# A change to a kernel

A Trainium2 kernel in Tile for eight cores. Each change is traced through the code before it is run; then its result is given, and at the end why.

## The inputs

From the reference program:

~~~python
kernel_name = 'mk_seq_postln_d1_jaxref_r4_94e149'
~~~

The reference program's inputs, by name, type and shape, before any split over the cores:

~~~text
L0_attn_x: bfloat16 [16, 1024, 256]
L0_attn_qW: bfloat16 [4, 64, 64]
L0_attn_qb: bfloat16 [4, 64]
L0_attn_kW: bfloat16 [4, 64, 64]
L0_attn_kb: bfloat16 [4, 64]
L0_attn_vW: bfloat16 [4, 64, 64]
L0_attn_vb: bfloat16 [4, 64]
L0_attn_oW: bfloat16 [4, 64, 64]
L0_attn_ob: bfloat16 [4, 64]
L0_attn_J: bfloat16 [256]
L0_ffn_router_w: bfloat16 [16, 256]
L0_ffn_correction_bias: bfloat16 [16]
L0_ffn_gate_w: bfloat16 [16, 256, 64]
L0_ffn_up_w: bfloat16 [16, 256, 64]
L0_ffn_down_w: bfloat16 [16, 64, 256]
L0_ffn_shared_gate_w: bfloat16 [512, 256]
L0_ffn_shared_up_w: bfloat16 [512, 256]
L0_ffn_shared_down_w: bfloat16 [256, 512]
~~~

## The kernel

This version passes the check below.

~~~python
import math
import numpy as np
import ml_dtypes
import concourse.bass as bass
import concourse.tile as tile
from concourse import mybir
BF = mybir.dt.bfloat16
F32 = mybir.dt.float32
I32 = mybir.dt.int32
AF = mybir.ActivationFunctionType
OP = mybir.AluOpType
AX = mybir.AxisListType
T = 1024
NB = 2
D = 256
def input_shard_spec():
    return {"L0_attn_x": (("core_a", "core_b", "hbm"), None, None)}
def _constants():
    f = np.zeros((128, 128 * (1 + 8 + 8 + 16) + 128), np.float32)
    ident = np.eye(128, dtype=np.float32)
    ns = np.zeros((128, 8, 128), np.float32)
    rb = np.zeros((128, 8, 128), np.float32)
    for i in range(8):
        for c in range(4):
            for d in range(16):
                ns[32 * c + d, i, 16 * i + d] = 1
                rb[16 * i + d, i, 32 * c + d] = 1
    ss = np.zeros((128, 4, 32), np.float32)
    sb = np.zeros((128, 4, 4, 128), np.float32)
    for g in range(4):
        for j in range(4):
            ss[32 * j + 16, g, 4 * g + j] = 1
            ss[32 * j + 16, g, 16 + 4 * g + j] = 1
            for q in range(4):
                sb[32 * q + 4 * g + j, q, g, 32 * j : 32 * j + 32] = 1
    return (
        np.concatenate(
            [ident, ns.reshape(128, -1), rb.reshape(128, -1), ss.reshape(128, -1), sb.reshape(128, -1)],
            axis=1,
        ).astype(ml_dtypes.bfloat16),
        ident,
    )
MIX = [[0, 1, 2, 3], [5, 0, 3, 6], [6, 7, 0, 1], [7, 2, 5, 0]]
BSIGN = np.array([[1, 1, 1, 1], [-1, 1, -1, 1], [-1, 1, 1, -1], [-1, -1, 1, 1]], np.float32)
def kernel(tc: tile.TileContext, ins: dict, outs: list) -> None:
    nc = tc.nc
    I = {k.replace("L0_", ""): v for k, v in ins.items()}
    x_in = I["attn_x"]
    out = outs[0]
    cb_np, id_np = _constants()
    cb_dram = nc.inline_tensor(cb_np, name="const_bf")
    id_dram = nc.inline_tensor(id_np, name="const_id")
    sg_dram = nc.inline_tensor(BSIGN, name="const_sign")
    from contextlib import ExitStack
    with ExitStack() as es:
        P1 = es.enter_context(tc.sbuf_pool(name="p1", bufs=1))
        P2 = es.enter_context(tc.sbuf_pool(name="p2", bufs=2))
        PP = es.enter_context(tc.sbuf_pool(name="pp", bufs=17))
        PB = es.enter_context(tc.tile_pool(name="big", bufs=3, space=bass.MemoryType.PSUM))
        PM = es.enter_context(tc.tile_pool(name="misc", bufs=2, space=bass.MemoryType.PSUM))
        DR = es.enter_context(tc.tile_pool(name="dram", bufs=2, space=bass.MemoryType.DRAM))
        def big():
            return PB.tile([128, 2, 512], F32, name="big")
        def misc():
            return PM.tile([128, 512], F32, name="misc")
        xtok = P1.tile([128, NB, 8, D], BF, name="xtok")
        def load_x(b, hf, eng):
            eng.dma_start(
                out=xtok[:, b, 4 * hf : 4 * hf + 4, :],
                in_=x_in[b, 512 * hf : 512 * hf + 512, :].rearrange("(n p) c -> p n c", p=128),
            )
        wst = {}
        for m in ("k", "q", "v"):
            wst[m] = P1.tile([128, 8, 64], BF, name="wst_" + m)
        bst = P1.tile([4, 4, 64], BF, name="bst")
        sgn = P1.tile([4, 4], F32, name="sgn")
        const = P1.tile([128, cb_np.shape[1]], BF, name="const")
        identf = P1.tile([128, 128], F32, name="identf")
        def load_w(m, hf, eng):
            eng.dma_start(
                out=wst[m][64 * hf : 64 * hf + 64, 0:4, :],
                in_=I["attn_%sW" % m][:, :, :].rearrange("w d o -> d w o"),
            )
        load_x(0, 0, nc.sync)
        load_w("k", 0, nc.scalar)
        load_w("k", 1, nc.scalar)
        nc.sync.dma_start(out=const[:, 0:128], in_=cb_dram[:, 0:128])
        load_x(0, 1, nc.sync)
        load_w("q", 0, nc.scalar)
        load_w("q", 1, nc.scalar)
        for n, m in enumerate("qkvo"):
            nc.sync.dma_start(out=bst[:, n, :], in_=I["attn_%sb" % m][:, :])
        nc.scalar.dma_start(out=sgn[:], in_=sg_dram[:, :])
        nc.sync.dma_start(out=const[:, 128:2176], in_=cb_dram[:, 128:2176])
        load_w("v", 0, nc.scalar)
        load_w("v", 1, nc.scalar)
        nc.sync.dma_start(out=const[:, 2176:], in_=cb_dram[:, 2176:])
        nc.sync.dma_start(out=identf[:], in_=id_dram[:, :])
        load_x(1, 0, nc.sync)
        load_x(1, 1, nc.sync)
        epsc = P1.tile([128, 1], F32, name="epsc")
        nc.vector.memset(epsc[:], 1e-6)
        ident = const[:, 0:128]
        o_ = 128
        NSEL = const[:, o_ : o_ + 1024].rearrange("p (i m) -> p i m", i=8)
        o_ += 1024
        RBC = const[:, o_ : o_ + 1024].rearrange("p (i m) -> p i m", i=8)
        o_ += 1024
        SSEL = const[:, o_ : o_ + 128].rearrange("p (g m) -> p g m", g=4)
        o_ += 128
        SBC = const[:, o_ : o_ + 2048].rearrange("p (q g m) -> p q g m", q=4, g=4)
        wq = P1.tile([128, 2, 4, 4, 32], BF, name="wq")
        wk = P1.tile([128, 2, 4, 4, 32], BF, name="wk")
        wv = P1.tile([128, 2, 4, 64], BF, name="wv")
        nc.gpsimd.memset(wk[:], 0.0)
        nc.gpsimd.memset(wq[:], 0.0)
        bl = P1.tile([4, 2, 4, 4, 32], BF, name="bl")
        nc.vector.memset(bl[:], 0.0)
        ones4 = P1.tile([4, 128], BF, name="ones4")
        nc.vector.memset(ones4[:], 1.0)
        V = [P1.tile([128, 8, 288], BF, name="V%d" % b) for b in range(NB)]
        def build(m, dst, engs):
            nc.vector.tensor_scalar_mul(wst[m][:, 4:8, :], wst[m][:, 0:4, :], -1.0)
            n = 0
            for ci in range(4):
                h0 = 64 * (ci % 2)
                kc = ci // 2
                for co in range(4):
                    src = wst[m][h0 : h0 + 64, MIX[ci][co], :]
                    if m != "v":
                        s = src.rearrange("p (g d) -> p g d", g=4)
                        d = dst[h0 : h0 + 64, kc, :, co, 0:16]
                    else:
                        s = src
                        d = dst[h0 : h0 + 64, kc, co, :]
                    e = engs[n % len(engs)]
                    n += 1
                    if e is nc.scalar:
                        e.copy(d, s)
                    else:
                        e.tensor_copy(d, s)
        build("k", wk, [nc.vector, nc.scalar, nc.gpsimd])
        build("q", wq, [nc.vector, nc.scalar, nc.gpsimd])
        for b in range(NB):
            nc.gpsimd.memset(V[b][:], 1.0)
        for co in range(4):
            nc.vector.tensor_scalar_mul(
                bl[:, :, :, co, 0:16],
                bst[:, 0:2, :].rearrange("p m (g d) -> p m g d", g=4),
                sgn[:, co : co + 1],
            )
        pb_ = misc()
        for m in range(2):
            for g in range(4):
                nc.tensor.matmul(
                    pb_[:, 4 * m + g : 4 * m + g + 1],
                    lhsT=bl[:, m, g, :, :].rearrange("p c d -> p (c d)"),
                    rhs=ones4[:, 0:1],
                    start=True,
                    stop=True,
                )
        bcol = P1.tile([128, 8], F32, name="bcol")
        nc.vector.tensor_copy(bcol[:], pb_[:, 0:8])
        blr = P1.tile([4, 2, 4, 64], BF, name="blr")
        for co in range(4):
            nc.vector.tensor_scalar_mul(blr[:, :, co, :], bst[:, 2:4, :], sgn[:, co : co + 1])
        pr_ = misc()
        nc.tensor.matmul(
            pr_[:], lhsT=ones4[:], rhs=blr[:].rearrange("p m c o -> p (m c o)"), start=True, stop=True
        )
        brow = P1.tile([128, 2, 256], F32, name="brow")
        nc.vector.tensor_copy(brow[:], pr_[:].rearrange("p (m o) -> p m o", m=2))
        xT = [P1.tile([128, 2, T], BF, name="xT%d" % b) for b in range(NB)]
        KT = [P1.tile([128, 4, T], BF, name="KT%d" % b) for b in range(NB)]
        QT = [P1.tile([128, 4, T], BF, name="QT%d" % b) for b in range(NB)]
        def xpose(b, hf, head):
            t = misc()
            tb = t[:].bitcast(BF).rearrange("p (k n) -> p k n", k=2)
            for i in range(4):
                for kc in range(2):
                    nc.tensor.transpose(
                        tb[:, kc, 128 * i : 128 * i + 128],
                        xtok[:, b, 4 * hf + i, 128 * kc : 128 * kc + 128],
                        ident,
                    )
            nc.vector.tensor_copy(xT[b][:, :, 512 * hf : 512 * hf + 512], tb)
        class Norm:
            pass
        def combo(st, i):
            g = 2 * st.gp + i // 4
            return g, "kq"[(i // 2) % 2], i % 2
        def norm_begin(b, gp, head):
            st = Norm()
            st.b, st.gp, st.head = b, gp, head
            st.qb = P1.tile([128, 8, 512], BF, name="qb")
            st.sq = P1.tile([128, 8, 512], BF, name="sq")
            return st
        def norm_proj(st, i):
            t = big()[:, 0, :] if st.head else misc()[:]
            g, m, blk = combo(st, i)
            w = wk if m == "k" else wq
            for kc in range(2):
                nc.tensor.matmul(
                    t,
                    lhsT=w[:, kc, g, :, :].rearrange("p c d -> p (c d)"),
                    rhs=xT[st.b][:, kc, 512 * blk : 512 * blk + 512],
                    start=(kc == 0),
                    stop=(kc == 1),
                )
            mi = 1 if m == "k" else 0
            col = bcol[:, 4 * mi + g : 4 * mi + g + 1]
            qv = st.qb[:, i, :]
            sv = st.sq[:, i, :]
            if st.head:
                nc.scalar.activation(qv, t, AF.Identity, bias=col)
                nc.vector.tensor_tensor(sv, qv, qv, op=OP.mult)
            else:
                nc.vector.tensor_scalar_add(qv, t, col)
                nc.gpsimd.tensor_tensor(sv, qv, qv, op=OP.mult)
        def newton(y, v, iters, pool, tag, last=None):
            sh = list(v.shape)
            vh = pool.tile(sh, F32, name=tag + "_vh")
            t = pool.tile(sh, F32, name=tag + "_t")
            nc.vector.tensor_scalar(
                y.bitcast(I32), v.bitcast(I32), -0.5, 1597463007.0, op0=OP.mult, op1=OP.add
            )
            nc.vector.tensor_scalar_mul(vh[:], v, -0.5)
            for k in range(iters):
                nc.vector.tensor_tensor(t[:], y, y, op=OP.mult)
                nc.vector.tensor_tensor(t[:], t[:], vh[:], op=OP.mult)
                dst = last if (last is not None and k == iters - 1) else y
                nc.vector.scalar_tensor_tensor(dst, t[:], 1.5, y, op0=OP.add, op1=OP.mult)
        def norm_sum(st):
            n2 = misc()
            for i in range(8):
                nc.tensor.matmul(n2[:], lhsT=NSEL[:, i, :], rhs=st.sq[:, i, :], start=(i == 0), stop=(i == 7))
            st.n2 = n2
            if st.head:
                norm_act(st)
        def norm_act(st):
            y = P1.tile([128, 512], F32, name="ny")
            st.r = P1.tile([128, 512], BF, name="nr")
            nc.scalar.activation(y[:], st.n2[:], AF.Ln, bias=epsc[:])
            nc.scalar.activation(st.r[:], y[:], AF.Exp, scale=-0.5)
        def norm_mul(st, i):
            t = big()[:, 0, :] if st.head else misc()[:]
            nc.tensor.matmul(t, lhsT=RBC[:, i, :], rhs=st.r[:], start=True, stop=True)
            g, m, blk = combo(st, i)
            dst = KT[st.b] if m == "k" else QT[st.b]
            nc.vector.tensor_tensor(dst[:, g, 512 * blk : 512 * blk + 512], st.qb[:, i, :], t, op=OP.mult)
        def vproj(b, pr):
            t = misc()
            for h in range(2):
                st = 2 * pr + h
                for kc in range(2):
                    nc.tensor.matmul(
                        t[:, 256 * h : 256 * h + 256],
                        lhsT=xT[b][:, kc, 128 * st : 128 * st + 128],
                        rhs=wv[:, kc, :, :].rearrange("p c o -> p (c o)"),
                        start=(kc == 0),
                        stop=(kc == 1),
                    )
            for h in range(2):
                st = 2 * pr + h
                nc.vector.tensor_tensor(
                    V[b][:, st, 0:272].rearrange("p (h d) -> p h d", d=17)[:, :, 0:16],
                    t[:, 256 * h : 256 * h + 256].rearrange("p (h d) -> p h d", d=16),
                    brow[:, 0, :].rearrange("p (h d) -> p h d", d=16),
                    op=OP.add,
                )
        def norm_pieces(b, gp, head):
            ps = []
            box = {}
            def beg():
                box["s"] = norm_begin(b, gp, head)
                norm_proj(box["s"], 0)
            ps.append((beg, 0.53, 0))
            for i in range(1, 8):
                ps.append((lambda i=i: norm_proj(box["s"], i), 0.53, 0 if i < 7 else 2))
            ps.append((lambda: norm_sum(box["s"]), 2.1, 1 if not head else 1))
            if not head:
                ps.append((lambda: norm_act(box["s"]), 0.0, 1))
            for i in range(8):
                ps.append((lambda i=i: norm_mul(box["s"], i), 0.27, 0))
            return ps
        def v_pieces(b):
            return [(lambda pr=pr: vproj(b, pr), 0.53, 0) for pr in range(4)]
        xpose(0, 0, True)
        xpose(0, 1, True)
        for p in norm_pieces(0, 0, True):
            p[0]()
        build("v", wv, [nc.gpsimd])
        early = v_pieces(0) + norm_pieces(0, 1, False)
        def proj_b1():
            return (
                [(lambda: xpose(1, 0, False), 0.6, 0), (lambda: xpose(1, 1, False), 0.6, 1)]
                + norm_pieces(1, 0, False)
                + v_pieces(1)
                + norm_pieces(1, 1, False)
            )
        wo = P1.tile([128, 4, 256], BF, name="wo")
        wg = P1.tile([128, 2, 1536], BF, name="wg")
        wu = P1.tile([128, 2, 1536], BF, name="wu")
        wd = P1.tile([128, 12, 256], BF, name="wd")
        rw = P1.tile([128, 2, 16], BF, name="rw")
        cbias = P1.tile([128, 16], F32, name="cbias")
        def late_weights():
            ps = []
            def loads():
                nc.gpsimd.memset(wo[:], 0.0)
                ost = P1.tile([16, 4, 8, 64], BF, name="ost", tag="qb")
                for g in range(4):
                    nc.sync.dma_start(
                        out=ost[:, g, 0:4, :],
                        in_=I["attn_oW"][:, 16 * g : 16 * g + 16, :].rearrange("w d o -> d w o"),
                    )
                for kc in range(2):
                    for w, nm in ((wg, "gate"), (wu, "up")):
                        nc.sync.dma_start(
                            out=w[:, kc, 0:1024].rearrange("p (e h) -> p e h", e=16),
                            in_=I["ffn_%s_w" % nm][:, 128 * kc : 128 * kc + 128, :].rearrange("e p h -> p e h"),
                        )
                nc.sync.dma_start(
                    out=wd[:, 0:8, :],
                    in_=I["ffn_down_w"][:, :, :].rearrange("(k e) h c -> (e h) k c", e=2),
                )
                return ost
            box = {}
            def p0():
                box["ost"] = loads()
                sst = P1.tile([128, 3, 4, 256], BF, name="sst", tag="sq")
                nc.sync.dma_start(
                    out=sst[:, 0], in_=I["ffn_shared_gate_w"][:, :].rearrange("(n p) c -> p n c", p=128)
                )
                nc.sync.dma_start(
                    out=sst[:, 1], in_=I["ffn_shared_up_w"][:, :].rearrange("(n p) c -> p n c", p=128)
                )
                nc.sync.dma_start(
                    out=sst[:, 2].rearrange("p a c -> p (a c)").rearrange("p (n s) -> p n s", n=2),
                    in_=I["ffn_shared_down_w"][:, :].rearrange("(n p) s -> p n s", p=128),
                )
                rst = P1.tile([16, 256], BF, name="rst")
                nc.sync.dma_start(out=rst[:], in_=I["ffn_router_w"][:, :])
                cst = P1.tile([128, 16], BF, name="cst")
                nc.sync.dma_start(
                    out=cst[:], in_=I["ffn_correction_bias"][:].unsqueeze(0).partition_broadcast(128)
                    if False
                    else bass_bcast(I["ffn_correction_bias"], 128, 16)
                )
                box.update(sst=sst, rst=rst, cst=cst)
            ps.append((p0, 0.0, 4))
            def p1():
                ost = box["ost"]
                nc.gpsimd.tensor_scalar(ost[:, :, 4:8, :], ost[:, :, 0:4, :], -1.0, 0.0, op0=OP.mult, op1=OP.add)
                for ci in range(4):
                    for co in range(4):
                        nc.gpsimd.tensor_copy(
                            wo[32 * ci : 32 * ci + 16, :, 64 * co : 64 * co + 64], ost[:, :, MIX[ci][co], :]
                        )
                nc.gpsimd.tensor_copy(cbias[:], box["cst"][:])
            ps.append((p1, 0.0, 0))
            def tr(which, half):
                sst = box["sst"]
                t = misc()
                tb = t[:].bitcast(BF)
                if which < 2:
                    dst = (wg, wu)[which]
                    for kc in range(2):
                        for i in range(2):
                            n = 2 * half + i
                            nc.tensor.transpose(
                                tb[:, 256 * kc + 128 * i : 256 * kc + 128 * i + 128],
                                sst[:, which, n, 128 * kc : 128 * kc + 128],
                                ident,
                            )
                    nc.vector.tensor_copy(
                        dst[:, :, 1024 + 256 * half : 1024 + 256 * half + 256],
                        tb[:, 0:512].rearrange("p (k n) -> p k n", k=2),
                    )
                else:
                    src = sst[:, 2].rearrange("p a c -> p (a c)").rearrange("p (n s) -> p n s", n=2)
                    for i in range(2):
                        ch = 2 * half + i
                        for n in range(2):
                            nc.tensor.transpose(
                                tb[:, 256 * i + 128 * n : 256 * i + 128 * n + 128],
                                src[:, n, 128 * ch : 128 * ch + 128],
                                ident,
                            )
                    nc.vector.tensor_scalar_mul(
                        wd[:, 8 + 2 * half : 10 + 2 * half, :],
                        tb[:, 0:512].rearrange("p (k n) -> p k n", k=2),
                        0.5,
                    )
            for which in range(3):
                for half in range(2):
                    ps.append((lambda which=which, half=half: tr(which, half), 0.35, 0))
            def rt():
                t = misc()
                tb = t[:].bitcast(BF)
                for kc in range(2):
                    nc.tensor.transpose(
                        tb[:, 16 * kc : 16 * kc + 16], box["rst"][:, 128 * kc : 128 * kc + 128], ident[0:16, 0:16]
                    )
                nc.vector.tensor_copy(rw[:], tb[:, 0:32].rearrange("p (k e) -> p k e", k=2))
            ps.append((rt, 0.2, 0))
            return ps
        def bass_bcast(h, p, n):
            a = h[:]
            return bass.AP(tensor=a.tensor, offset=a.offset, ap=[[0, p], [1, n]])
        class Blk:
            pass
        def attn_units(b, t0, TB):
            nsc = 512 // TB
            U = 8 // nsc
            B = Blk()
            B.b, B.t0, B.TB = b, t0, TB
            B.P = {}
            B.O = P2.tile([128, 4, TB], BF, name="O")
            def scores(g, u):
                tl = [big(), big()]
                for s in range(nsc):
                    sc = nsc * u + s
                    for j in range(4):
                        nc.tensor.matmul(
                            tl[j // 2][:, j % 2, s * TB : (s + 1) * TB],
                            lhsT=KT[b][32 * j : 32 * j + 32, g, 128 * sc : 128 * sc + 128],
                            rhs=QT[b][32 * j : 32 * j + 32, g, t0 : t0 + TB],
                            start=True,
                            stop=True,
                        )
                return tl
            def exps(g, u, tl):
                for k in range(2):
                    p = PP.tile([128, 2, 512], BF, name="P")
                    nc.scalar.activation(p[:], tl[k][:], AF.Exp, scale=0.25)
                    B.P[(g, u, k)] = p
            def burst(g):
                av = misc()
                for sc in range(8):
                    u, s = sc // nsc, sc % nsc
                    for j in range(4):
                        h = 4 * j + g
                        nc.tensor.matmul(
                            av[32 * j : 32 * j + 32, 0:TB],
                            lhsT=V[b][:, sc, 17 * h : 17 * h + 32],
                            rhs=B.P[(g, u, j // 2)][:, j % 2, s * TB : (s + 1) * TB],
                            start=(sc == 0),
                            stop=(sc == 7),
                        )
                nc.vector.tensor_copy(B.O[:, g, :], av[:, 0:TB])
            B.units = [(g, u) for g in range(4) for u in range(U)]
            B.U = U
            B.scores, B.exps, B.burst = scores, exps, burst
            return B
        def post_pieces(B):
            b, t0, TB = B.b, B.t0, B.TB
            nq = TB // 128
            ps = []
            S = Blk()
            def sums():
                cs = misc()
                for q in range(nq):
                    for g in range(4):
                        nc.tensor.matmul(
                            cs[32 * q : 32 * q + 32, 0:128],
                            lhsT=SSEL[:, g, :],
                            rhs=B.O[:, g, 128 * q : 128 * q + 128],
                            start=(g == 0),
                            stop=(g == 3),
                        )
                S.rc = rcs[B.no % 2]
                with nc.allow_low_precision(reason="softmax denominators, used in bf16"):
                    nc.vector.reciprocal(S.rc[0 : 32 * nq, :], cs[0 : 32 * nq, 0:128])
                S.On = P1.tile([128, 4, TB], BF, name="On")
            ps.append((sums, 0.5, 1))
            def bc(gs):
                t = misc()
                for n, g in enumerate(gs):
                    for q in range(nq):
                        nc.tensor.matmul(
                            t[:, TB * n + 128 * q : TB * n + 128 * q + 128],
                            lhsT=SBC[:, q, g, :],
                            rhs=S.rc[:, :],
                            start=True,
                            stop=True,
                        )
                nc.vector.tensor_tensor(
                    S.On[:, gs[0] : gs[-1] + 1, :],
                    B.O[:, gs[0] : gs[-1] + 1, :],
                    t[:, 0 : TB * len(gs)].rearrange("p (g n) -> p g n", g=len(gs)),
                    op=OP.mult,
                )
            per = 512 // TB
            for g0 in range(0, 4, per):
                ps.append((lambda g0=g0: bc(list(range(g0, min(4, g0 + per)))), 0.3, 0 if g0 + per < 4 else 2))
            def ln_stats(y, mv, i):
                st = P2.tile([128, 6], F32, name="bst6")
                nc.vector.bn_stats(st[:], y)
                nc.vector.bn_aggr(mv[:, i, :], st[:])
            def ln_rstd(mv, n, tag):
                v = P2.tile([128, n], F32, name=tag + "v")
                y = P2.tile([128, n], F32, name=tag + "y")
                nc.vector.tensor_scalar_add(v[:], mv[:, 0:n, 1], 1e-5)
                newton(y[:], v[:], 3, P2, tag)
                return y
            def oproj(pr):
                if pr == 0:
                    S.y = P1.tile([128, nq, 256], F32, name="y1")
                    S.mv = P2.tile([128, 4, 2], F32, name="mv1")
                n = min(2, nq)
                t = misc()
                for i in range(n):
                    tt = 2 * pr + i
                    xt = (t0 // 128) + tt
                    xb = P2.tile([128, 256], F32, name="xb")
                    nc.gpsimd.tensor_tensor(xb[:], xtok[:, b, xt, :], brow[:, 1, :], op=OP.add)
                    for g in range(4):
                        nc.tensor.matmul(
                            t[:, 256 * i : 256 * i + 256],
                            lhsT=S.On[:, g, 128 * tt : 128 * tt + 128],
                            rhs=wo[:, g, :],
                            start=(g == 0),
                            stop=(g == 3),
                        )
                    nc.vector.tensor_tensor(S.y[:, tt, :], t[:, 256 * i : 256 * i + 256], xb[:], op=OP.add)
                    ln_stats(S.y[:, tt, :], S.mv, tt)
            for pr in range(max(1, nq // 2)):
                ps.append((lambda pr=pr: oproj(pr), 1.05, 0))
            def ln1():
                S.x1 = P2.tile([128, nq, 256], F32, name="x1")
                r = ln_rstd(S.mv, nq, "l1")
                for tt in range(nq):
                    nc.vector.tensor_scalar(
                        S.x1[:, tt, :], S.y[:, tt, :], S.mv[:, tt, 0:1], r[:, tt : tt + 1],
                        op0=OP.subtract, op1=OP.mult,
                    )
            ps.append((ln1, 0.0, 3))
            FB = min(256, TB)
            for f in range(TB // FB):
                ps += ffn_pieces(S, b, t0 + f * FB, f * FB // 128, FB, ln_stats, ln_rstd)
            return ps
        blk_no = [0]
        def ffn_pieces(S, b, t0, tt0, FB, ln_stats, ln_rstd):
            nt = FB // 128
            nch = 512 // FB
            F = Blk()
            ps = []
            def xt():
                t = misc()
                for kc in range(2):
                    for i in range(nt):
                        nc.tensor.transpose(
                            t[:, FB * kc + 128 * i : FB * kc + 128 * i + 128],
                            S.x1[:, tt0 + i, 128 * kc : 128 * kc + 128],
                            identf[:],
                        )
                F.xb = P2.tile([128, 2, FB], BF, name="x1Tb")
                F.xl = P1.tile([128, 2, FB], BF, name="x1Tl")
                tv = t[:, 0 : 2 * FB].rearrange("p (k n) -> p k n", k=2)
                nc.vector.tensor_copy(F.xb[:], tv)
                nc.vector.tensor_tensor(F.xl[:], tv, F.xb[:], op=OP.subtract)
                F.h = P2.tile([128, 12, FB], BF, name="h")
            ps.append((xt, 0.6, 2))
            def router():
                n = nt
                t = misc()
                for i in range(n):
                    for z in range(4):
                        nc.tensor.matmul(
                            t[:, 16 * i : 16 * i + 16],
                            lhsT=(F.xb if z < 2 else F.xl)[:, z % 2, 128 * i : 128 * i + 128],
                            rhs=rw[:, z % 2, :],
                            start=(z == 0),
                            stop=(z == 3),
                        )
                F.rt = t
            def router_act():
                n = nt
                t = F.rt
                R = lambda nm, sh: P1.tile([128] + sh, F32, name="r_" + nm)
                G = nc.vector
                s = P2.tile([128, n, 16], F32, name="r_s")
                F.s = s
                sb = R("sb", [n, 16])
                nc.scalar.activation(s[:].rearrange("p n e -> p (n e)"), t[:, 0 : 16 * n], AF.Exp, scale=-1.0)
                G.tensor_scalar_add(s[:], s[:], 1.0)
                G.reciprocal(s[:], s[:])
                G.tensor_tensor(sb[:], s[:], cbias[:].unsqueeze(1).to_broadcast([128, n, 16]), op=OP.add)
                q = sb[:].rearrange("p n (g e) -> p (n g) e", g=4)
                mx = R("mx", [4 * n, 2])
                sm = R("sm", [4 * n, 2])
                gs = R("gs", [4 * n])
                g2 = R("g2", [4 * n])
                G.tensor_tensor(mx[:], q[:, :, 0:2], q[:, :, 2:4], op=OP.max)
                G.tensor_tensor(sm[:], q[:, :, 0:2], q[:, :, 2:4], op=OP.add)
                G.tensor_tensor(gs[:], mx[:, :, 0], mx[:, :, 1], op=OP.add)
                G.tensor_tensor(g2[:], sm[:, :, 0], sm[:, :, 1], op=OP.max)
                G.tensor_tensor(gs[:], gs[:], g2[:], op=OP.max)
                gt = R("gt", [n, 4, 4])
                eq = R("eq", [n, 4, 4])
                gv = gs[:].rearrange("p (n g) -> p n g", g=4)
                other = gv.unsqueeze(2).to_broadcast([128, n, 4, 4])
                mine = gv.unsqueeze(3).to_broadcast([128, n, 4, 4])
                G.tensor_tensor(gt[:], other, mine, op=OP.is_gt)
                G.tensor_tensor(eq[:], other, mine, op=OP.is_equal)
                G.tensor_tensor(eq[:], eq[:], tri[:].unsqueeze(1).to_broadcast([128, n, 4, 4]), op=OP.mult)
                G.tensor_tensor(gt[:], gt[:], eq[:], op=OP.add)
                rk = R("rk", [n, 4])
                G.reduce_sum(rk[:], gt[:], axis=AX.X)
                G.tensor_scalar(rk[:], rk[:], 1.5, -1e30, op0=OP.is_gt, op1=OP.mult)
                mk = R("mk", [n, 16])
                G.tensor_tensor(
                    mk[:].rearrange("p n (g e) -> p n g e", g=4),
                    sb[:].rearrange("p n (g e) -> p n g e", g=4),
                    rk[:].unsqueeze(3).to_broadcast([128, n, 4, 4]),
                    op=OP.add,
                )
                t8 = R("t8", [n, 8])
                rep = R("rep", [n, 16])
                for i in range(n):
                    G.max(t8[:, i, :], mk[:, i, :])
                G.tensor_copy(t8[:, :, 4:8], t8[:, :, 0:4])
                for i in range(n):
                    G.match_replace(rep[:, i, :], t8[:, i, :], mk[:, i, :], 1e30)
                G.tensor_tensor(rep[:], rep[:], mk[:], op=OP.not_equal)
                G.tensor_tensor(s[:], s[:], rep[:], op=OP.mult)
                ws = R("ws", [n])
                G.reduce_sum(ws[:], s[:], axis=AX.X)
                G.tensor_scalar_add(ws[:], ws[:], 1e-20)
                G.reciprocal(ws[:], ws[:])
                G.tensor_scalar_mul(ws[:], ws[:], 0.5)
                G.tensor_tensor(s[:], s[:], ws[:].unsqueeze(2).to_broadcast([128, n, 16]), op=OP.mult)
            def combine():
                n = nt
                s = F.s
                G = nc.vector
                t2 = misc()
                for i in range(n):
                    nc.tensor.transpose(t2[0:16, 128 * i : 128 * i + 128], s[:, i, :], identf[:])
                ct = P2.tile([16, FB], BF, name="ct")
                G.tensor_copy(ct[:], t2[0:16, 0:FB])
                cd = DR.tile([16, 256], BF, name="cd")
                nc.sync.dma_start(out=cd[:, 0:FB], in_=ct[:])
                F.cb = P2.tile([128, 8, FB], BF, name="cb")
                a = cd[:, 0:FB]
                for e1 in range(2):
                    nc.sync.dma_start(
                        out=F.cb[64 * e1 : 64 * e1 + 64, :, :],
                        in_=bass.AP(
                            tensor=a.tensor, offset=a.offset + 256 * e1, ap=[[0, 64], [512, 8], [1, FB]]
                        ),
                    )
            def chunk_pe(c0):
                t = big()
                for half, w in ((0, wg), (1, wu)):
                    for i in range(nch):
                        c = c0 + i
                        for kc in range(2):
                            nc.tensor.matmul(
                                t[:, half, FB * i : FB * i + FB],
                                lhsT=w[:, kc, 128 * c : 128 * c + 128],
                                rhs=F.xb[:, kc, :],
                                start=(kc == 0),
                                stop=(kc == 1),
                            )
                F.t = t
            def chunk_act(c0):
                t = F.t
                th = P2.tile([128, 512], F32, name="th")
                a = P2.tile([128, 512], F32, name="a")
                nc.scalar.activation(th[:], t[:, 0, :], AF.Tanh, scale=0.5)
                nc.vector.scalar_tensor_tensor(a[:], th[:], 1.0, t[:, 0, :], op0=OP.add, op1=OP.mult)
                hv = F.h[:, c0 : c0 + nch, :].rearrange("p c n -> p (c n)")
                nc.vector.tensor_tensor(hv, a[:], t[:, 1, :], op=OP.mult)
            def scale(c0):
                hv = F.h[:, c0 : c0 + nch, :].rearrange("p c n -> p (c n)")
                nc.gpsimd.tensor_tensor(
                    hv, hv, F.cb[:, c0 : c0 + nch, :].rearrange("p c n -> p (c n)"), op=OP.mult
                )
            order = list(range(8, 12, nch)) + list(range(0, 8, nch))
            ps.append((router, 0.3, 1))
            ps.append((router_act, 0.0, 0))
            for n_, c0 in enumerate(order):
                ps.append((lambda c0=c0: chunk_pe(c0), 1.15, 1))
                ps.append((lambda c0=c0: chunk_act(c0), 0.0, 0))
                if n_ == min(3, len(order) - 1):
                    ps.append((combine, 0.3, 0))
            for c0 in range(0, 8, nch):
                ps.append((lambda c0=c0: scale(c0), 0.0, 0 if c0 + nch < 8 else 2))
            def down(i, part):
                if i == 0 and part == 0:
                    F.y = P1.tile([128, 2, 256], F32, name="y2")
                    F.mv = P2.tile([128, 2, 2], F32, name="mv2")
                if part == 0:
                    F.dt = misc()
                t = F.dt
                ch = list(range(8, 12)) + list(range(8))
                for n in range(6 * part, 6 * part + 6):
                    nc.tensor.matmul(
                        t[:, 0:256],
                        lhsT=F.h[:, ch[n], 128 * i : 128 * i + 128],
                        rhs=wd[:, ch[n], :],
                        start=(n == 0),
                        stop=(n == 11),
                    )
                if part == 1:
                    nc.vector.tensor_tensor(F.y[:, i, :], t[:, 0:256], S.x1[:, tt0 + i, :], op=OP.add)
                    ln_stats(F.y[:, i, :], F.mv, i)
            for i in range(nt):
                for part in range(2):
                    ps.append((lambda i=i, part=part: down(i, part), 0.8, 0))
            def fin():
                r = ln_rstd(F.mv, nt, "l2")
                o = P2.tile([128, nt, 256], BF, name="o")
                for i in range(nt):
                    nc.vector.tensor_scalar(
                        o[:, i, :], F.y[:, i, :], F.mv[:, i, 0:1], r[:, i : i + 1],
                        op0=OP.subtract, op1=OP.mult,
                    )
                every = DR.tile([128, 8, nt * 256], BF, name="every")
                with tc.collective(replica_groups=[list(range(8))], shared_outs=[every[:]], sems=1) as cc:
                    (recv,) = cc.sems
                    inc = cc.remote_dma_broadcast_einops(
                        every[:], o[:].rearrange("p n c -> p (n c)"), remote_sem=recv, repeat="R p f -> S p R f"
                    )
                    cc.wait_inc(recv, 16, acquire=[every[:]])
                dst = out[:, :, :].rearrange("(r b) t c -> b r t c", b=2)[b]
                for i in range(nt):
                    nc.sync.dma_start(
                        out=dst[:, t0 + 128 * i : t0 + 128 * i + 128, :].rearrange("r p c -> p r c"),
                        in_=every[:].rearrange("p r (n c) -> p r n c", n=nt)[:, :, i, :],
                    )
            ps.append((fin, 0.0, 0))
            return ps
        rcs = [P1.tile([128, 128], BF, name="rc%d" % i) for i in range(2)]
        for t_ in rcs:
            nc.gpsimd.memset(t_[:], 1.0)
        tri = P1.tile([128, 4, 4], F32, name="tri")
        nc.gpsimd.memset(tri[:], 0.0)
        for i in range(1, 4):
            nc.gpsimd.memset(tri[:, i, 0:i], 1.0)
        blocks = [(b, t0, 256) for b in range(NB) for t0 in range(0, T, 256)]
        steps = []
        for no, (b, t0, TB) in enumerate(blocks):
            B = attn_units(b, t0, TB)
            B.no = no
            steps += [(B, g, u) for (g, u) in B.units]
        late = late_weights()
        chains = [[0, early]]
        slow = [14, proj_b1()]
        bursts = []
        slow_end = next(k for k, st in enumerate(steps) if st[0].b == 1) - 3
        def run(now, budget):
            for due, fn in list(bursts):
                if now >= due:
                    fn()
                    budget -= 1.2
                    bursts.remove((due, fn))
            for ch in chains:
                while ch[1] and ch[0] <= now and (ch[1][0][1] <= budget or budget >= 1.3):
                    fn, cost, gap = ch[1].pop(0)
                    fn()
                    budget -= cost
                    ch[0] = now + gap
            while chains and not chains[0][1]:
                chains.pop(0)
            return budget
        with tc.manual_schedule(engines={mybir.EngineType.PE, mybir.EngineType.Activation}):
            nxt = steps[0][0].scores(*steps[0][1:])
            for k, (B, g, u) in enumerate(steps):
                cur = nxt
                if k + 1 < len(steps):
                    n = steps[k + 1]
                    if n[2] == 0 and n[1] == 2 and n[0].no == 0:
                        while early:
                            early.pop(0)[0]()
                        chains.append([k, late])
                    if n[0].b == 1 and steps[k][0].b == 0:
                        while slow[1]:
                            slow[1].pop(0)[0]()
                    nxt = n[0].scores(*n[1:])
                B.exps(g, u, cur)
                if u == B.U - 1:
                    def go(B=B, g=g):
                        B.burst(g)
                        if g == 3:
                            while late:
                                late.pop(0)[0]()
                            chains.append([0, post_pieces(B)])
                            chains[-1][0] = k + 1
                    bursts.append((k + 2, go))
                left = run(k, 1.35)
                while not late and slow[1] and slow[0] <= k and (left > 0.3 or len(slow[1]) > 1.5 * (slow_end - k)):
                    fn, cost, gap = slow[1].pop(0)
                    fn()
                    left -= cost
                    slow[0] = k + gap
            k += 1
            while bursts or any(c[1] for c in chains):
                run(k, 100.0)
                k += 1
~~~

## The check

Each version is built for the chip and then run in the instruction-level simulator with its race detector on. The run must end, and the outputs must be finite and agree with the reference within bounds. A version can fail by a data race, a semaphore race, a deadlock, NaN or inf, wrong values, a read of memory that it has not written, or a refusal by the build. The simulator fills memory that was never written with NaN and refuses most reads of bytes that still belong to an earlier tile. Tile gives a tile its slot at its first write; tiles of one tag take their slots in the order in which the code first writes them, while other ready work may be reordered; a deadlock over slots is found when the kernel is built.

## Change 1, to the kernel above

~~~diff
--- before.py
+++ after.py
@@ -67,7 +67,7 @@
         def load_x(b, hf, eng):
             eng.dma_start(
                 out=xtok[:, b, 4 * hf : 4 * hf + 4, :],
-                in_=x_in[b, 512 * hf : 512 * hf + 512, :].rearrange("(n p) c -> p n c", p=128),
+                in_=x_in[b, :, :].rearrange("(p n) c -> p n c", n=8)[:, 4 * hf : 4 * hf + 4, :],
             )
         wst = {}
         for m in ("k", "q", "v"):
@@ -216,7 +216,7 @@
                 nc.vector.tensor_tensor(sv, qv, qv, op=OP.mult)
             else:
                 nc.vector.tensor_scalar_add(qv, t, col)
-                nc.gpsimd.tensor_tensor(sv, qv, qv, op=OP.mult)
+                (nc.vector if st.b == 0 else nc.gpsimd).tensor_tensor(sv, qv, qv, op=OP.mult)
         def newton(y, v, iters, pool, tag, last=None):
             sh = list(v.shape)
             vh = pool.tile(sh, F32, name=tag + "_vh")
@@ -277,9 +277,11 @@
             ps.append((beg, 0.53, 0))
             for i in range(1, 8):
                 ps.append((lambda i=i: norm_proj(box["s"], i), 0.53, 0 if i < 7 else 2))
-            ps.append((lambda: norm_sum(box["s"]), 2.1, 1 if not head else 1))
-            if not head:
-                ps.append((lambda: norm_act(box["s"]), 0.0, 1))
+            def nsum():
+                norm_sum(box["s"])
+                if not head:
+                    acts.append(lambda: norm_act(box["s"]))
+            ps.append((nsum, 1.6, 2))
             for i in range(8):
                 ps.append((lambda i=i: norm_mul(box["s"], i), 0.27, 0))
             return ps
@@ -410,6 +412,10 @@
             return bass.AP(tensor=a.tensor, offset=a.offset, ap=[[0, p], [1, n]])
         class Blk:
             pass
+        acts = []
+        def flush_acts():
+            while acts:
+                acts.pop(0)()
         def attn_units(b, t0, TB):
             nsc = 512 // TB
             U = 8 // nsc
@@ -432,12 +438,16 @@
                 return tl
             def exps(g, u, tl):
                 for k in range(2):
+                    if k == 1:
+                        flush_acts()
                     p = PP.tile([128, 2, 512], BF, name="P")
                     nc.scalar.activation(p[:], tl[k][:], AF.Exp, scale=0.25)
                     B.P[(g, u, k)] = p
-            def burst(g):
-                av = misc()
-                for sc in range(8):
+            def burst(g, half):
+                if half == 0:
+                    B.av = misc()
+                av = B.av
+                for sc in range(4 * half, 4 * half + 4):
                     u, s = sc // nsc, sc % nsc
                     for j in range(4):
                         h = 4 * j + g
@@ -448,7 +458,8 @@
                             start=(sc == 0),
                             stop=(sc == 7),
                         )
-                nc.vector.tensor_copy(B.O[:, g, :], av[:, 0:TB])
+                if half == 1:
+                    nc.vector.tensor_copy(B.O[:, g, :], av[:, 0:TB])
             B.units = [(g, u) for g in range(4) for u in range(U)]
             B.U = U
             B.scores, B.exps, B.burst = scores, exps, burst
@@ -502,7 +513,7 @@
                 v = P2.tile([128, n], F32, name=tag + "v")
                 y = P2.tile([128, n], F32, name=tag + "y")
                 nc.vector.tensor_scalar_add(v[:], mv[:, 0:n, 1], 1e-5)
-                newton(y[:], v[:], 3, P2, tag)
+                newton(y[:], v[:], 2, P2, tag)
                 return y
             def oproj(pr):
                 if pr == 0:
@@ -641,11 +652,11 @@
                 ct = P2.tile([16, FB], BF, name="ct")
                 G.tensor_copy(ct[:], t2[0:16, 0:FB])
                 cd = DR.tile([16, 256], BF, name="cd")
-                nc.sync.dma_start(out=cd[:, 0:FB], in_=ct[:])
+                nc.gpsimd.dma_start(out=cd[:, 0:FB], in_=ct[:])
                 F.cb = P2.tile([128, 8, FB], BF, name="cb")
                 a = cd[:, 0:FB]
                 for e1 in range(2):
-                    nc.sync.dma_start(
+                    nc.gpsimd.dma_start(
                         out=F.cb[64 * e1 : 64 * e1 + 64, :, :],
                         in_=bass.AP(
                             tensor=a.tensor, offset=a.offset + 256 * e1, ap=[[0, 64], [512, 8], [1, FB]]
@@ -664,9 +675,8 @@
                                 start=(kc == 0),
                                 stop=(kc == 1),
                             )
-                F.t = t
-            def chunk_act(c0):
-                t = F.t
+                acts.append(lambda: chunk_act(c0, t))
+            def chunk_act(c0, t):
                 th = P2.tile([128, 512], F32, name="th")
                 a = P2.tile([128, 512], F32, name="a")
                 nc.scalar.activation(th[:], t[:, 0, :], AF.Tanh, scale=0.5)
@@ -679,11 +689,12 @@
                     hv, hv, F.cb[:, c0 : c0 + nch, :].rearrange("p c n -> p (c n)"), op=OP.mult
                 )
             order = list(range(8, 12, nch)) + list(range(0, 8, nch))
-            ps.append((router, 0.3, 1))
-            ps.append((router_act, 0.0, 0))
+            def router_all():
+                router()
+                acts.append(router_act)
+            ps.append((router_all, 0.3, 1))
             for n_, c0 in enumerate(order):
-                ps.append((lambda c0=c0: chunk_pe(c0), 1.15, 1))
-                ps.append((lambda c0=c0: chunk_act(c0), 0.0, 0))
+                ps.append((lambda c0=c0: chunk_pe(c0), 0.8, 1))
                 if n_ == min(3, len(order) - 1):
                     ps.append((combine, 0.3, 0))
             for c0 in range(0, 8, nch):
@@ -709,7 +720,7 @@
                     ln_stats(F.y[:, i, :], F.mv, i)
             for i in range(nt):
                 for part in range(2):
-                    ps.append((lambda i=i, part=part: down(i, part), 0.8, 0))
+                    ps.append((lambda i=i, part=part: down(i, part), 0.8, 0, part == 0))
             def fin():
                 r = ln_rstd(F.mv, nt, "l2")
                 o = P2.tile([128, nt, 256], BF, name="o")
@@ -725,12 +736,8 @@
                         every[:], o[:].rearrange("p n c -> p (n c)"), remote_sem=recv, repeat="R p f -> S p R f"
                     )
                     cc.wait_inc(recv, 16, acquire=[every[:]])
-                dst = out[:, :, :].rearrange("(r b) t c -> b r t c", b=2)[b]
-                for i in range(nt):
-                    nc.sync.dma_start(
-                        out=dst[:, t0 + 128 * i : t0 + 128 * i + 128, :].rearrange("r p c -> p r c"),
-                        in_=every[:].rearrange("p r (n c) -> p r n c", n=nt)[:, :, i, :],
-                    )
+                dst = out[:, :, :].rearrange("(r b) (p n) c -> b p r (n c)", b=2, n=8)[b]
+                nc.sync.dma_start(out=dst[:, :, 2 * t0 : 2 * t0 + 256 * nt], in_=every[:])
             ps.append((fin, 0.0, 0))
             return ps
         rcs = [P1.tile([128, 128], BF, name="rc%d" % i) for i in range(2)]
@@ -740,32 +747,52 @@
         nc.gpsimd.memset(tri[:], 0.0)
         for i in range(1, 4):
             nc.gpsimd.memset(tri[:, i, 0:i], 1.0)
-        blocks = [(b, t0, 256) for b in range(NB) for t0 in range(0, T, 256)]
+        blocks = [(0, t0, 256) for t0 in range(0, T, 256)]
+        blocks += [(1, 0, 256), (1, 256, 256), (1, 512, 256), (1, 768, 128), (1, 896, 128)]
         steps = []
         for no, (b, t0, TB) in enumerate(blocks):
             B = attn_units(b, t0, TB)
             B.no = no
             steps += [(B, g, u) for (g, u) in B.units]
         late = late_weights()
-        chains = [[0, early]]
-        slow = [14, proj_b1()]
+        chains = [[0, early, 0]]
+        slow = [14, proj_b1(), 0]
         bursts = []
         slow_end = next(k for k, st in enumerate(steps) if st[0].b == 1) - 3
+        lock = [None]
+        def step_chain(ch, now):
+            p = ch[1].pop(0)
+            p[0]()
+            ch[0] = now + p[2]
+            ch[2] += 1
+            lock[0] = ch if len(p) > 3 and p[3] else None
+            return p[1]
+        def can(ch, now):
+            if not ch[1] or ch[0] > now or lock[0] not in (None, ch):
+                return False
+            if ch in chains:
+                i = chains.index(ch)
+                if i > 0 and chains[i - 1][1] and chains[i - 1][2] < ch[2] + 5:
+                    return False
+            return True
         def run(now, budget):
             for due, fn in list(bursts):
                 if now >= due:
                     fn()
-                    budget -= 1.2
+                    budget -= 0.55
                     bursts.remove((due, fn))
-            for ch in chains:
-                while ch[1] and ch[0] <= now and (ch[1][0][1] <= budget or budget >= 1.3):
-                    fn, cost, gap = ch[1].pop(0)
-                    fn()
-                    budget -= cost
-                    ch[0] = now + gap
+            for ch in list(chains):
+                while can(ch, now) and (ch[1][0][1] <= budget or budget >= 1.0):
+                    budget -= step_chain(ch, now)
             while chains and not chains[0][1]:
                 chains.pop(0)
             return budget
+        def drain(ch, now):
+            while lock[0] not in (None, ch):
+                step_chain(lock[0], now)
+            while ch[1]:
+                step_chain(ch, now)
+                flush_acts()
         with tc.manual_schedule(engines={mybir.EngineType.PE, mybir.EngineType.Activation}):
             nxt = steps[0][0].scores(*steps[0][1:])
             for k, (B, g, u) in enumerate(steps):
@@ -773,30 +800,28 @@
                 if k + 1 < len(steps):
                     n = steps[k + 1]
                     if n[2] == 0 and n[1] == 2 and n[0].no == 0:
-                        while early:
-                            early.pop(0)[0]()
-                        chains.append([k, late])
-                    if n[0].b == 1 and steps[k][0].b == 0:
-                        while slow[1]:
-                            slow[1].pop(0)[0]()
+                        flush_acts()
+                        drain(chains[0], k)
+                        chains[:] = [[k, late, 0]]
+                    if n[0].b == 1 and steps[k][0].b == 0 and slow[1]:
+                        flush_acts()
+                        drain(slow, k)
                     nxt = n[0].scores(*n[1:])
                 B.exps(g, u, cur)
-                if u == B.U - 1:
-                    def go(B=B, g=g):
-                        B.burst(g)
-                        if g == 3:
-                            while late:
-                                late.pop(0)[0]()
-                            chains.append([0, post_pieces(B)])
-                            chains[-1][0] = k + 1
+                if u % (B.U // 2) == B.U // 2 - 1:
+                    half = u // (B.U // 2)
+                    def go(B=B, g=g, half=half):
+                        B.burst(g, half)
+                        if g == 3 and half == 1:
+                            if late:
+                                drain(chains[0], k)
+                            chains.append([k + 1, post_pieces(B), 0])
                     bursts.append((k + 2, go))
                 left = run(k, 1.35)
-                while not late and slow[1] and slow[0] <= k and (left > 0.3 or len(slow[1]) > 1.5 * (slow_end - k)):
-                    fn, cost, gap = slow[1].pop(0)
-                    fn()
-                    left -= cost
-                    slow[0] = k + gap
+                while not late and can(slow, k) and (left > 0.3 or len(slow[1]) > 1.5 * (slow_end - k)):
+                    left -= step_chain(slow, k)
             k += 1
-            while bursts or any(c[1] for c in chains):
+            while bursts or any(c[1] for c in chains) or acts:
                 run(k, 100.0)
+                flush_acts()
                 k += 1
~~~

### Trace

1. Hunks in order.
- `load_x`: `xtok[p, b, n]` now holds token 8p+n.
- `norm_proj`: the square for batch 0 moves to VectorE.
- `norm_pieces`: `nsum` defers `norm_act` into `acts`; gap 2.
- `acts`/`flush_acts`: flushed between the two exps of a step.
- `burst`: two halves; one "misc" bank `B.av` is held between them.
- `newton`: 3 iterations become 2.
- `combine`: DMAs move to the gpsimd queue.
- `chunk_pe`/`router_all`: their activations go through `acts`.
- `down`: part 0 carries a lock flag.
- `fin`: one output DMA.
- Blocks: the last block of batch 1 becomes two of TB=128.
- Scheduler: `step_chain`, `can`, `drain`, half-burst dues.

2. Does the token permutation stay consistent? `xpose` puts `xtok[:, b, 4*hf+i]` at columns 128(4hf+i)+p, so column 128n+p is token 8p+n in K, Q and V alike. No mask or position is used, so key order is free. The residual reads `xtok[:, b, xt, :]` with xt=(t0//128)+tt, the same n. The output view `"(r b) (p n) c -> b p r (n c)"` puts n at columns 256n; t0=128n gives 2*t0=256n. For t0=896, nt=1 the slice is 1792:2048. `every[:]` is [128, 8, 256·nt], which matches. Input and output permutations cancel.

3. `newton` with two iterations: a seed error near 3.4% falls to about 0.17%, then about 5e-6. That is far below bf16 output rounding.

4. Is each deferred activation emitted before its consumer? `nsum` at step k sets ch[0]=k+2; `exps` of k+1 flushes `norm_act`, which writes `st.r`; `norm_mul` comes at k+2. `chunk_pe` has gap 1, so `scale` and `down` run after the flush that writes `F.h`. `router_all` has gap 1, and `combine` follows four chunks. `drain` flushes after each piece, and the tail flushes after each `run`. In the head, `norm_sum` calls `norm_act` directly. The chunk lambda binds its own `t` and `c0`. No consumer precedes its writer.

5. Burst halves. TB=256: nsc=2, U=4; after u=1, half 0 covers sc 0..3, so u=0,1; half 1 covers u=2,3. TB=128: nsc=4, U=2, `B.U // 2`=1, half=u, sc//4=half. `start` only at sc=0 and `stop` at sc=7. The four j outputs lie in four quadrants of the bank, and the Trainium skill's PSUM page says `first_mm` clears bits per bank and quadrant, so the open groups do not disturb each other. Other work lands in other banks. P tiles live about four steps, eight tiles, under 17.

6. Can three "misc" holders block the PE with two slots? Step k: `av` open, `F.rt` waits in `acts`, then slow's `norm_proj` wants a slot. PE waits for `F.rt`. ACT next runs exp0 of k+1, whose scores were emitted before `norm_proj`, then the router Exp, which frees `F.rt`. PE resumes. For `F.dt`, `lock` bars every other chain until part 1, while a burst may take only the other slot; half 1 needs no new one. Before the two forced drains `flush_acts()` runs, and at k=7 and k=63 no `av` is open, since each half 0 falls due in the later `run(k)`. No ring forms.

7. "big", three slots: scores(k+1) hold two and a chunk the third. A second chunk in the same step waits for exp0(k+1), which needs only the earlier scores. Its Tanh comes next on ACT. Scores(k+2) follow. This progresses.

8. Is `chains[0]` present at k=7? Early costs: two v pieces at k=0 and k=1, then projections 2,1,2,1,2 for k=2..6 (bursts at 3 and 5). Eight projections are done at k=6 and `nsum` remains, so the list is not empty. V[0] is complete after k=1, before the first burst at k=3. K/Q of groups 2 and 3 are drained before `nxt` for g=2. Whatever is left of batch 1 is drained at 63 before its first scores.

9. Tail: bursts come every step from 114, leaving 1.35−0.55=0.8. `oproj` costs 1.05 and needs budget 1.05 or ≥1.0. So chain 6 stalls at piece 3 until step 127, and chain 7 cannot start, since `can` wants chain 6 at 5. Does O (two slots) jam? O(6) is released by its bc pieces, and blocks 7 and 8 use both slots; no ninth successor exists. So no jam there.

10. Does x1 (two slots) jam when chains 6, 7, 8 run together with budget 100? Chain 6 has 23 pieces, chains 7 and 8 have 15.
- k=128: c6 oproj, ln1 (5); c7 sums (1).
- 131: c6 xt; c7 bc. 133: c6 router; c7 oproj. 134: c6 chunk; c7 ln1.
- 137: c7 xt (5); c8 sums. 138: c6 combine, chunk. 139: last c6 chunk, c7 router, c8 bc.
- 140: c6 scales (18). 141: c7 chunk (8); c8 oproj, ln1: x1(8) must wait for x1(6).
- 142: c6 downs and fin, emitted before xt(8) at 144 or later.

PE therefore reaches the downs that release x1(6) before it meets xt(8). VectorE is not in `manual_schedule`, so those ready ops can pass the waiting ln1(8). `x1Tl`, `On`, `y1` and `y2` each have their last read emitted before the next first write by the same counts.

11. Can the lock starve its owner? Chain 7's part 1 is piece 13 and needs c6≥18 or empty; c6 is empty after 142. In the main loop, a chain at piece 18 needs a finished predecessor. Closed. Normal chains: starting at s, bc is done by about s+1 to s+5, while O is rewritten near s+19.

12. TB=128 shapes. `combine` reads offset 256·e1 with pitch 512, count 8, run 128; the `cd` rows are 256 wide and columns 0:128 were written. `sums` writes rc rows 0:32; the other rows hold 1.0 or old finite values, and `SBC` q=0 is zero there. One bc covers four groups in 512 columns. `down`: nt=1. Tiles shrink within existing tags, so space does not grow.

13. Operands: the VectorE square is SBUF bf16, all starting at partition 0. The gpsimd DMAs neither cast nor transpose, which the Trainium skill's DMA page leaves to either path; Tile orders `ct`, `cd` and `cb`. The engine of the remote broadcast is not shown in the printed lines.

14. Weighing. No fault stands. The riskiest new access is x1(8) at the tail, closed by the c6 downs being emitted at 142 before xt(8); next is `B.av` held across steps, closed by `lock` and `flush_acts` inside `exps`. Remaining doubt lies in slot order at build time. The forecast is a pass.

Verdict before the run: it passes the check (chance of passing: 77 in 100).

### Result

The version passed the check.

## Why change 1 passed

A near version deadlocked:

~~~text
concourse.bass_interp.DeadlockException: Deadlock detected!
Tile xb_5623 (needed by I-5624, InstTensorTensor from kernel.py::528) is waiting for a slot of tag 'xb' (without tag= or offset=, a tile's tag is its name) of pool 'p2' (bufs=2); all of that tag's slots are held by xb_5584, xb_5594.
Tile On_5322 (needed by I-5367, InstTensorTensor from kernel.py::499) is waiting for a slot of tag 'On' (without tag= or offset=, a tile's tag is its name) of pool 'p1' (bufs=1); all of that tag's slots are held by On_4852.
[cut]
~~~

From that version to this one:

~~~diff
--- before.py
+++ after.py
@@ -756,6 +756,6 @@
             steps += [(B, g, u) for (g, u) in B.units]
         late = late_weights()
-        chains = [[0, early]]
-        slow = [14, proj_b1()]
+        chains = [[0, early, 0]]
+        slow = [14, proj_b1(), 0]
         bursts = []
         slow_end = next(k for k, st in enumerate(steps) if st[0].b == 1) - 3
@@ -765,8 +765,15 @@
             p[0]()
             ch[0] = now + p[2]
+            ch[2] += 1
             lock[0] = ch if len(p) > 3 and p[3] else None
             return p[1]
         def can(ch, now):
-            return ch[1] and ch[0] <= now and lock[0] in (None, ch)
+            if not ch[1] or ch[0] > now or lock[0] not in (None, ch):
+                return False
+            if ch in chains:
+                i = chains.index(ch)
+                if i > 0 and chains[i - 1][1] and chains[i - 1][2] < ch[2] + 5:
+                    return False
+            return True
         def run(now, budget):
             for due, fn in list(bursts):
@@ -796,5 +803,5 @@
                         flush_acts()
                         drain(chains[0], k)
-                        chains[:] = [[k, late]]
+                        chains[:] = [[k, late, 0]]
                     if n[0].b == 1 and steps[k][0].b == 0 and slow[1]:
                         flush_acts()
@@ -809,5 +816,5 @@
                             if late:
                                 drain(chains[0], k)
-                            chains.append([k + 1, post_pieces(B)])
+                            chains.append([k + 1, post_pieces(B), 0])
                     bursts.append((k + 2, go))
                 left = run(k, 1.35)
~~~

The easiest break is at the tail. From step 114 a half-burst falls due every step, leaving 1.35 − 0.55 = 0.8, while `oproj` costs 1.05 and `run` otherwise wants `budget >= 1.0`. A 256-wide chain can therefore stall after its `bc` pieces, with tag `On` (one slot, pool `p1`) still to be read by its `oproj`. A younger chain's `sums` (0.5) and `bc` (0.3) are cheap enough to be emitted meanwhile.

In this version `can` returns False when `chains[i - 1][2] < ch[2] + 5`. A younger chain's first write to `On` is its second piece, so the older one must have emitted six pieces: for a 256-wide chain `sums`, two `bc`, `oproj`, `ln1` and `xt`. The last reads of the old `On`, the matmuls of `oproj`, then precede the younger `bc` matmuls on the manually ordered PE.

The near version's `can` tests only that pieces remain, the due step and the lock. Its message fits: `On_5322`, for the multiply I-5367, waits on `On_4852`; `xb_5623` waits on `xb_5584` and `xb_5594`, likely written by the delayed `oproj`. How the ring closes, likely through PE order and held "misc" banks, is not in the printed lines of the message. The lag is the kernel's code; one slot for `On` comes from code and message. The build found this deadlock, so no program reached a chip.

The trace in hindsight. The forecast was right. Steps 9 to 11 decided it: they recount the five-piece lag, the 0.8 budget and the tail order. The recount agrees: 23 and 15 pieces, `oproj`(6) at 128 before `bc`(7) at 131, downs(6) at 142 before `xt`(8) at 144.

Step 4 is false in "`combine` follows four chunks" for TB=128: `order` has three entries there, so it follows three; the conclusion stands.

Step 10 closes `On` in one clause, and step 14 ranks x1(8) first, although the near run failed at `On` and `xb`; no step checks `xb`. The pass settles the slot-order doubt of step 14. Step 13 leaves the broadcast's engine to unprinted lines.

To carry over. When post-processing chains that share single-slot tags are interleaved by a cost budget on a hand-ordered engine, check that a younger chain's first write of each such tag is emitted only after the older chain's last read, above all where the budget can stall the older one.
